# A change to a kernel

A Trainium2 kernel in raw Bass. Each change is traced through the code before it is run; then its result is given, and at the end why.

## The inputs

From the reference program:

~~~python
kernel_name = 'mk_flamingo_gated_d4_seqx_r8_42c45b'
~~~

The reference program's inputs, by name, type and shape:

~~~text
x: float32 [32, 128, 128]
ctx_1024: float32 [32, 128, 128]
mask_Bx1x1xS2_ik0: int32 [32, 1, 1, 128]
mask_1x1xSxS2_ff0: float32 [1, 1, 128, 128]
g_xattn: float32 [4]
g_ffn: float32 [4]
L0_xattn_Wq: float32 [128, 128]
L0_xattn_bq: float32 [128]
L0_xattn_Wk: float32 [128, 128]
L0_xattn_bk: float32 [128]
L0_xattn_Wv: float32 [128, 128]
L0_xattn_bv: float32 [128]
L0_xattn_Wo: float32 [128, 128]
L0_xattn_bo: float32 [128]
L0_ffn_router_w: float32 [8, 128]
L0_ffn_router_b: float32 [8]
L0_ffn_expert_weights: float32 [8, 128, 128]
L1_xattn_w_q: float32 [1024, 128]
L1_xattn_w_k: float32 [1024, 128]
L1_xattn_w_v: float32 [1024, 128]
L1_xattn_w_o: float32 [128, 1024]
L1_ffn_Wr: float32 [128, 8]
L1_ffn_W1: float32 [8, 128, 512]
L1_ffn_b1: float32 [8, 512]
L1_ffn_W2: float32 [8, 512, 128]
L1_ffn_b2: float32 [8, 128]
L2_xattn_Wq: float32 [128, 128]
L2_xattn_bq: float32 [128]
L2_xattn_Wk: float32 [128, 128]
L2_xattn_bk: float32 [128]
L2_xattn_Wv: float32 [128, 128]
L2_xattn_bv: float32 [128]
L2_xattn_Wo: float32 [128, 128]
L2_xattn_bo: float32 [128]
L2_ffn_rW1: float32 [128, 256]
L2_ffn_rb1: float32 [256]
L2_ffn_rW2: float32 [256, 4]
L2_ffn_rb2: float32 [4]
L2_ffn_We1: float32 [4, 128, 512]
L2_ffn_be1: float32 [4, 512]
L2_ffn_We2: float32 [4, 512, 128]
L2_ffn_be2: float32 [4, 128]
L3_xattn_Wq: float32 [128, 128]
L3_xattn_bq: float32 [128]
L3_xattn_Wk: float32 [128, 128]
L3_xattn_bk: float32 [128]
L3_xattn_Wv: float32 [8, 8]
L3_xattn_bv: float32 [8]
L3_xattn_Wo: float32 [128, 8]
L3_xattn_bo: float32 [128]
L3_ffn_w1: float32 [512, 128]
L3_ffn_conv_w: float32 [512, 1, 3]
L3_ffn_conv_b: float32 [512]
L3_ffn_w2: float32 [128, 512]
~~~

## The kernel

This version passes the check below. Parts that the changes do not touch are left out, as marked.

~~~python
import numpy as np
import concourse.bass as bass
from concourse import mybir
from contextlib import ExitStack
F32 = mybir.dt.float32
BF16 = mybir.dt.bfloat16
I32 = mybir.dt.int32
ALU = mybir.AluOpType
ACT = mybir.ActivationFunctionType
X_AXIS = mybir.AxisListType.X
NB, S, D = 32, 128, 128
NP = NB // 2
P = 128
H = 16
DK = D // H
# ... lines 16 to 20 left out
def wait(eng, sem, value):
    if isinstance(value, int) and value <= 0:
        return
    eng.wait_ge(sem, value)
# ... lines 25 to 32 left out
def pairs(eng, body, n=NB):
    for b in (0, 1):
        body(b, b, 0)
    with eng.Fori(1, n // 2) as i:
        for u in range(2):
            body(i * 2 + u, u, i)
def ahead(eng, first, second, n=NB, lead=1):
    for b in range(lead):
        first(b, b)
    for b in (0, 1):
        first(b + lead, (b + lead) % 2)
        second(b, b)
    with eng.Fori(1, n // 2 - 1) as i:
        for u in range(2):
            first(i * 2 + (u + lead), (u + lead) % 2)
            second(i * 2 + u, u)
    for b in (n - 2, n - 1):
        if b + lead < n:
            first(b + lead, (b + lead) % 2)
        second(b, b % 2)
# ... lines 53 to 61 left out
def cols(t, b, n):
    return t[:, bass.ds(b * n, n)]
def keep_clock(nc, st, bank, n):
    for _ in range(n):
        nc.tensor.matmul(bank, st.identb[:, :], st.own_rows[:, 0:4, :].rearrange("p b k -> p (b k)"), start=True, stop=True)
class Loads:
    def __init__(self, nc, name):
        self.sem, self.total = nc.alloc_semaphore(f"loaded_{name}"), 0
# ... lines 70 to 72 left out
def weight_tiles(nc, st, sb):
    st.small = {}
# ... lines 75 to 77 left out
        st.small[layer] = dict(w_q=tile("w_q", [P, D]), w_k=tile("w_k", [P, D]), w_v=tile("w_v", [P, D]),
                               w_o=tile("w_o", [P, D]),
                               b_q=tile("b_q", [P, 1]), b_k=tile("b_k", [P, 1]), b_v=tile("b_v", [P, D]),
                               b_o=tile("b_o", [P, D]))
    shared = sb("early_weights_or_value_parts", [P, 3 * GB * QUADS * (4 * 32 + DK)])
    st.v_parts = shared[:, :].bitcast(BF16).rearrange("p (s u k) -> p s u k", s=3, k=4 * 32 + DK)
    st.wide = {n: shared[:, i * H * DKW:(i + 1) * H * DKW] for i, n in enumerate(("w_q", "w_k", "w_v", "w_o"))}
    st.linear = dict(w_e=shared[:, 4 * H * DKW:4 * H * DKW + 8 * D].rearrange("p (e d) -> p e d", d=D), w_r=sb("w_r_f0", [P, 8]),
                     b_r=sb("b_r_f0", [P, 8]))
    st.wide["w_o"] = st.wide["w_o"].rearrange("p (c n) -> p c n", n=D)
    st.capacity = dict(w_r=sb("w_r_f1", [P, 8]), b1=sb("b1_f1", [P, 8, 4]), b2=sb("b2_f1", [P, 8]))
# ... lines 89 to 95 stand in the diff
                   conv_b=sb("conv_b_f3", [P, 512]), w_tap=spare[:, 2560:4096].rearrange("p (k h) -> p k h", k=3),
                   w2_int=sb("w2_int_f3", [P, 4, D], BF16),
                   bias3=sb("bias3_f3", [P, 512], BF16), out_scale=sb("out_scale_f3", [P, 1]))
    st.loads = {n: Loads(nc, n) for n in ("attn0", "linear", "wide", "capacity", "attn2", "gelu", "attn3", "conv")}
def load_small(st, arg, eng, layer):
    pre, t, load = f"L{layer}_xattn_", st.small[layer], st.loads[f"attn{layer}"]
# ... lines 102 to 106 left out
    if layer == 3:
        for h in range(H):
            own = slice(h * DK, (h + 1) * DK)
            load(eng, t["w_v"][own, own], arg[pre + "Wv"])
# ... lines 111 to 153 left out
def setup(nc, st, arg):
    with ExitStack() as ctx:
        def sem(n):
            return nc.alloc_semaphore(n)
# ... lines 158 to 170 left out
        def _(pool):
# ... lines 172 to 190 left out
            own = st.own_rows[:, :, :].rearrange("p b (j g e) -> p b j g e", j=4, g=4)
# ... lines 192 to 196 left out
            for half in range(2):
# ... lines 198 to 201 left out
                rows = slice(half * 64, half * 64 + 64)
# ... lines 203 to 219 left out
def norm_scalars(nc, st, ctx, tag):
    chain, var_ready, std_ready, rstd_ready = (nc.alloc_semaphore(f"{n}_{tag}")
                                               for n in ("ln_chain", "ln_var", "ln_std", "ln_rstd"))
    s6 = st.stats[:, :].rearrange("p (b s) -> p b s", s=6)
    def on_vector(dve):
        link = Chain(dve, chain)
# ... lines 226 to 235 left out
        nc.vector.reciprocal(st.rstd[:, :], st.ln_tmp[:, :]).then_inc(rstd_ready, 1)
# ... lines 237 to 258 left out
def attention_small(nc, st, arg, layer, mask=None, select=False):
    GW = GB * S
    KV0, TQ0 = (3, NG) if select else (EARLY, 2)
    with ExitStack() as ctx:
        def sb(n, shape, dt=F32):
            return ctx.enter_context(nc.sbuf_tensor(f"{n}_{layer}", shape, dt))
        def ps(n, width, dt=F32):
            return ctx.enter_context(nc.psum_tensor(f"{n}_{layer}", [P, width], dt))
        def sem(n):
            return nc.alloc_semaphore(f"{n}_{layer}")
# ... lines 269 to 275 left out
        spare = st.early_spare if layer == 3 else st.conv_spare
# ... lines 277 to 297 left out
            both, dense = sb("both", [P, DENSE, 2, 2, S]), sb("dense", [P, DENSE, 2, 2, S])
# ... lines 299 to 324 left out
        gate = st.tanh_g[:, layer:layer + 1]
        scale = 1.0 / np.sqrt(float(DK))
        tiled = mask == "pairs"
# ... lines 328 to 366 left out
        def gather_heads(eng, i, batches=(0, 1), halves=(0, 1)):
            eng.wait_ge(s["both_done"], 2 * i + batches[-1] + 1)
            wait(eng, s["heads_ready"], 2 * (i - DENSE + 1))
            own = slice(batches[0], batches[-1] + 1)
            for half in halves:
                rows = slice(64 * half, 64 * half + 64)
# ... lines 373 to 455 left out
                p.tensor_copy(high, neg).then_inc(s["split"], 1)
                pool.wait_ge(s["split"], 3 * b + 1)
                p.tensor_tensor(left, neg, high, ALU.subtract).then_inc(s["split"], 1)
                pool.wait_ge(s["split"], 3 * b + 2)
                p.tensor_copy(mid, left).then_inc(s["split"], 1)
# ... lines 461 to 492 left out
        def _(pe):
# ... lines 494 to 547 left out
            def score_heads(to, still, moving, b, pair, stop):
                at = slice(b % GB * S, b % GB * S + S)
                still, moving = still[b // GB % RING], moving[b // GB % RING]
                for j in range(4):
                    for half in range(2):
                        rows = slice(64 * half, 64 * half + 64)
# ... lines 554 to 707 left out
        def _(act):
            ln_scalar(act)
            if mask == "keys":
                rows = arg["key_mask"].rearrange("(b k) -> b k", k=S)
# ... lines 712 to 848 left out
        def _(dve):
# ... lines 850 to 920 left out
            def maximum(b, pair):
                if not real(b):
                    return
                dve.wait_ge(s_done[pair], b + 1)
                wait(dve, s["spread_ready"], b - 1)
                first = 0
                if pair == 1 and turns_rows(b - 1):
                    v.tensor_reduce(neg_max[:, b % 2, 8:12], scores[1][:, lower].rearrange("p (h k) -> p h k", k=S),
                                    axis=X_AXIS, op=ALU.max, negate=True).then_inc(s["max_low"], 1)
                    first = 4
                v.tensor_reduce(neg_max[:, b % 2, 8 * pair + first:8 * pair + 8],
                                scores[pair][:, first * S:].rearrange("p (h k) -> p h k", k=S),
                                axis=X_AXIS, op=ALU.max, negate=True).then_inc(max_done[pair], 1)
            def normalise_heads(b):
                if not real(b):
                    return
                if not select:
# ... lines 938 to 942 left out
                    v.reciprocal(inverse[:, b % 2, :], dense[:, b // 2 % DENSE, 1, b % 2, :]).then_inc(s["inv_done"], 1)
                    return
                dve.wait_ge(s["sums_done"], b + 1)
                v.reciprocal(inverse[:, 0, :], heads[b % 2][:, S:2 * S]).then_inc(s["inv_done"], 1)
                dve.wait_ge(s["inv_done"], b + 1)
                wait(dve, s["y_done"], b - 1)
                v.tensor_tensor(heads_t[:, b % 2, :], heads[b % 2][:, 0:S], inverse[:, 0, :], ALU.mult) \
                    .then_inc(s["heads_ready"], 1)
            def add_result(b):
                if not real(b):
                    return
                dve.wait_ge(s["y_done"], b + 1)
# ... lines 955 to 993 left out
class Feed:
    def __init__(self, nc, st, ctx, tag, banks, rows=None):
        self.nc, self.st, self.banks, self.ring = nc, st, banks, NP if rows is not None else 2
        self.xn = ctx.enter_context(nc.sbuf_tensor(f"xn_{tag}", [P, 2, 2 * D], F32)) if rows is None else rows
        self.xn_t = ctx.enter_context(nc.sbuf_tensor(f"xn_t_{tag}", [P, 2, 2 * S], F32))
        self.xn_done, self.xt_done, self.xnt_done = (
            nc.alloc_semaphore(f"{n}_{tag}") for n in ("xn_done", "xt_done", "xnt_done"))
    def vector(self, dve, p, r, base):
        if self.ring == 2:
            wait(dve, self.xt_done, p + (base - 1))
        self.normalise(p, r).then_inc(self.xn_done, 1)
    def normalise(self, p, r):
        st = self.st
# ... lines 1007 to 1011 left out
    def tensor(self, pe, p, r, base):
        pe.wait_ge(self.xn_done, p + (base + 1))
        wait(pe, self.xnt_done, p + (base - 1))
        for u in range(2):
            last = self.nc.tensor.transpose(self.banks[r % 2][:, u * S:(u + 1) * S], self.xn[:, r, u * D:(u + 1) * D],
                                            self.st.ident[:, :])
        last.then_inc(self.xt_done, 1)
    def scalar(self, act, p, r, base, out=None):
        act.wait_ge(self.xt_done, p + (base + 1))
        self.nc.scalar.activation(self.xn_t[:, r, :] if out is None else out, self.banks[r][:, 0:2 * S], ACT.Copy) \
            .then_inc(self.xnt_done, 1)
class Router:
    def __init__(self, nc, ctx, tag, n_experts):
        self.nc, self.e, self.tag = nc, n_experts, tag
        def sb(n, width):
# ... lines 1027 to 1033 stand in the diff
        return t[:, :].rearrange("p (b e) -> p b e", e=self.e)
    def wide(self):
        return self.top[:, :].unsqueeze(2).to_broadcast([P, NB, self.e])
    def pool(self, pool):
        for e in range(self.e):
            last = self.nc.gpsimd.memset(self.rank[:, e:e + 1], float(self.e - e))
        return last
    def scalar(self, act):
        act.wait_ge(self.shifted, 1)
        self.nc.scalar.activation(self.left[:, :], self.prob[:, :], ACT.Exp).then_inc(self.exp_done, 1)
    def vector(self, dve, link, logits_ps, bias):
        v = self.nc.vector
        prob, left, chosen, hit, wide = self.view(self.prob), self.view(self.left), self.view(self.chosen), \
            self.view(self.hit), self.wide()
        rank = self.rank[:, :].unsqueeze(1).to_broadcast([P, NB, self.e])
        lg = logits_ps[:, 0:NB * self.e].rearrange("p (b e) -> p b e", e=self.e)
        if bias is None:
            link(v.tensor_copy(prob, lg))
        else:
            link(v.tensor_tensor(prob, lg, bias.unsqueeze(1).to_broadcast([P, NB, self.e]), ALU.add))
        link(v.tensor_reduce(self.top[:, :], prob, axis=X_AXIS, op=ALU.max))
        link(v.tensor_tensor(prob, prob, wide, ALU.subtract))
        dve.sem_inc(self.shifted, 1)
        dve.wait_ge(self.exp_done, 1)
        link(v.tensor_reduce(self.top[:, :], left, axis=X_AXIS, op=ALU.add))
        link(v.reciprocal(self.top[:, :], self.top[:, :]))
        link(v.tensor_tensor(prob, left, wide, ALU.mult))
        link(v.tensor_copy(left, prob))
        for k in range(2):
            link(v.tensor_reduce(self.top[:, :], left, axis=X_AXIS, op=ALU.max))
            link(v.tensor_tensor(hit, left, wide, ALU.is_equal))
            link(v.tensor_tensor(hit, hit, rank, ALU.mult))
            link(v.tensor_reduce(self.top[:, :], hit, axis=X_AXIS, op=ALU.max))
            link(v.tensor_tensor(hit, hit, wide, ALU.is_equal))
            if k == 0:
                link(v.tensor_copy(chosen, hit))
                link(v.scalar_tensor_tensor(out=self.left[:, :], in0=self.hit[:, :], scalar=-2.0, in1=self.left[:, :],
                                            op0=ALU.mult, op1=ALU.add))
            else:
                link(v.tensor_tensor(chosen, chosen, hit, ALU.add))
    def choose(self, dve, link, logits_ps, bias):
        v = self.nc.vector
        prob, left, chosen, hit, wide = self.view(self.prob), self.view(self.left), self.view(self.chosen), \
            self.view(self.hit), self.wide()
        rank = self.rank[:, :].unsqueeze(1).to_broadcast([P, NB, self.e])
        lg = logits_ps[:, 0:NB * self.e].rearrange("p (b e) -> p b e", e=self.e)
        if bias is None:
            link(v.tensor_copy(prob, lg))
        else:
            link(v.tensor_tensor(prob, lg, bias.unsqueeze(1).to_broadcast([P, NB, self.e]), ALU.add))
        link(v.tensor_reduce(self.top[:, :], prob, axis=X_AXIS, op=ALU.max))
        link(v.tensor_tensor(prob, prob, wide, ALU.subtract))
        dve.sem_inc(self.shifted, 1)
        link(v.scalar_tensor_tensor(out=hit, in0=prob, scalar=0.0, in1=rank, op0=ALU.is_equal, op1=ALU.mult))
        link(v.tensor_reduce(self.top[:, :], hit, axis=X_AXIS, op=ALU.max))
        link(v.tensor_tensor(chosen, hit, wide, ALU.is_equal))
        dve.wait_ge(self.exp_done, 1)
        link(v.scalar_tensor_tensor(out=self.prob[:, :], in0=self.chosen[:, :], scalar=-2.0, in1=self.left[:, :],
                                    op0=ALU.mult, op1=ALU.add))
        link(v.tensor_reduce(self.top[:, :], prob, axis=X_AXIS, op=ALU.max))
        link(v.tensor_tensor(hit, prob, wide, ALU.is_equal))
        link(v.tensor_tensor(hit, hit, rank, ALU.mult))
        link(v.tensor_reduce(self.top[:, :], hit, axis=X_AXIS, op=ALU.max))
        link(v.tensor_tensor(hit, hit, wide, ALU.is_equal))
        link(v.tensor_tensor(chosen, chosen, hit, ALU.add))
    def share(self, link, out, factor=None):
        v = self.nc.vector
        left, out = self.view(self.left), out[:, :].rearrange("p (b e) -> p b e", e=self.e)
        link(v.tensor_reduce(self.top[:, :], left, axis=X_AXIS, op=ALU.add))
        link(v.reciprocal(self.top[:, :], self.top[:, :]))
        if factor is not None:
            link(v.tensor_scalar(self.top[:, :], self.top[:, :], factor, None, ALU.mult))
        return v.tensor_tensor(out, left, self.wide(), ALU.mult)
def linear_experts(nc, st, arg):
    E, EPS = 8, 1e-10
    with ExitStack() as ctx:
        def sb(n, shape, dt=F32):
            return ctx.enter_context(nc.sbuf_tensor(f"{n}_f0", shape, dt))
        def ps(n):
            return ctx.enter_context(nc.psum_tensor(f"{n}_f0", [P, 512], F32))
        def sem(n):
            return nc.alloc_semaphore(f"{n}_f0")
        w_e, w_r, b_r = st.linear["w_e"], st.linear["w_r"], st.linear["b_r"]
        xn_t_all = sb("xn_t_all", [P, NP * 2 * S])
        z = sb("z", [P, 2, 2, 4 * D])
        bank = [ps(f"bank{i}") for i in range(8)]
        xt_ps, xt_ps2, logits = bank[0], bank[1], bank[2]
        direct = [[bank[4], bank[5]], [bank[0], bank[1]]]
        scaled = [[bank[6], bank[7]], [bank[2], bank[3]]]
        const, logit_done, direct_done, scaled_done, z_done, x_done, weights_done, chain = (
            sem(n) for n in "const logit_done direct_done scaled_done z_done x_done weights_done chain".split())
# ... lines 1125 to 1128 left out
        router = Router(nc, ctx, "f0", E)
# ... lines 1130 to 1137 left out
        def _(pool):
            router.pool(pool).then_inc(const, 1)
# ... lines 1140 to 1156 left out
        def _(pe):
            pe.wait_ge(st.loads["linear"].sem, st.loads["linear"].total)
            def logits_of(p):
# ... lines 1160 to 1163 left out
                last.then_inc(logit_done, 1)
            keep_clock(nc, st, bank[7][:, :], 10)
            feed.tensor(pe, 0, 0, 0)
            for p in range(NP):
                if p + 1 < NP:
                    feed.tensor(pe, p + 1, (p + 1) % 2, 0)
                keep_clock(nc, st, bank[7][:, :], 1)
                logits_of(p)
            def experts(p, r):
                for k, (banks, done) in enumerate(((direct[r], direct_done), (scaled[r], scaled_done))):
                    for u in range(2):
                        if k == 0:
                            wait(pe, summed[u], p * 4 - 4)
                        elif u == 0:
                            wait(pe, z_done, p * 2 - 2)
                        last = nc.tensor.matmul(banks[u][:, :], xn_t_all[:, bass.ds(p * 2 * S + u * S, S)],
# ... lines 1180 to 1187 stand in the diff
            keep_clock(nc, st, bank[4][:, :], 16)
        @block.scalar
        def _(act):
            ln_scalar(act)
            pairs(act, lambda p, r, half: feed.scalar(act, p, r, 0, out=cols(xn_t_all, p, 2 * S)), NP)
            router.scalar(act)
            act.wait_ge(weights_done, 1)
# ... lines 1195 to 1202 left out
            pairs(act, weigh, NP)
        @block.vector
        def _(dve):
            ln_vector(dve)
            link = Chain(dve, chain)
            pairs(dve, lambda p, r, half: feed.vector(dve, p, r, 0), NP)
# ... lines 1209 to 1232 stand in the diff
                for e in range(4):
                    for u in range(2):
                        if e == 0:
                            dve.wait_ge(direct_done, p * 2 + (u + 1))
                        else:
                            dve.wait_ge(summed[u], p * 4 + e)
                        xb = st.x[:, bass.ds(p * 2 * D + u * D, D)]
# ... lines 1240 to 1247 left out
            pairs(dve, add_experts, NP)
            statistics(NP - 1)
def capacity_experts(nc, st, arg):
    E, HID, CAP = 8, 512, int(S / 8 * 1.25)
    WR = 4
    EC, HC, NS = E * CAP, HID // P, NB * CAP
    HALF = NS // 2
    with ExitStack() as ctx:
        def sb(n, shape, dt=F32):
            return ctx.enter_context(nc.sbuf_tensor(f"{n}_f1", shape, dt))
        def ps(n):
            return ctx.enter_context(nc.psum_tensor(f"{n}_f1", [P, 512], F32))
        def sem(n):
            return nc.alloc_semaphore(f"{n}_f1")
# ... lines 1262 to 1286 stand in the diff
                wait(sp, y_done, 2 * (e - WR + 1))
                sp.dma_start(w1[:, e % WR, :], w1_d[e]).then_inc(w_sem[e % WR], 16)
                sp.dma_start(w2[:, e % WR, :, :], w2_d[e].rearrange("(c p) d -> p c d", p=P)).then_inc(w_sem[e % WR], 16)
# ... lines 1290 to 1306 stand in the diff
            def logits_of(p, r):
                keep_clock(nc, st, bank[0][:, :], 1)
                pe.wait_ge(feed.xnt_done, p + 1)
                for u in range(2):
                    last = nc.tensor.matmul(logits[:, bass.ds(p * 2 * E + u * E, E)], feed.xn_t[:, r, u * S:(u + 1) * S],
                                            w_r[:, :], start=True, stop=True)
                last.then_inc(logit_done, 1)
            keep_clock(nc, st, bank[0][:, :], 10)
            feed.tensor(pe, 0, 0, 0)
            for p in range(NP):
# ... lines 1317 to 1327 stand in the diff
                for u in range(2):
                    last = nc.tensor.matmul(bank[r][:, u * EC:(u + 1) * EC], feed.xn[:, p, u * D:(u + 1) * D],
                                            select[:, r, u * EC:(u + 1) * EC], start=True, stop=True)
                last.then_inc(xs_done, 1)
            for p in range(NP):
                gather(p, p % 2)
            pe.wait_ge(xs_copied, NP)
            def hidden_of(e):
                pe.wait_ge(w_sem[e % WR], 32 * (e // WR + 1))
                for c in range(HC):
                    for h in range(2):
                        k = e * 2 * HC + 2 * c + h
                        wait(pe, h_copied, k - 3)
                        nc.tensor.matmul(bank[k % 4][:, 0:HALF], w1[:, e % WR, c * P:(c + 1) * P],
                                         x_slots[:, e, h * HALF:(h + 1) * HALF], start=True, stop=True).then_inc(h_done, 1)
            def result_of(e):
                pe.wait_ge(h_copied, 2 * HC * (e + 1))
                for h in range(2):
                    wait(pe, y_copied, 2 * e + h - 1)
                    for c in range(HC):
                        last = nc.tensor.matmul(bank[4 + h][:, 0:HALF], w2[:, e % WR, c, :],
                                                hidden[:, e % 2, c, h * HALF:(h + 1) * HALF], start=(c == 0), stop=(c == HC - 1))
                    last.then_inc(y_done, 1)
            hidden_of(0)
            for e in range(E):
                if e < E - 1:
# ... lines 1354 to 1368 stand in the diff
                wait(pe, x_scaled, p - 1)
                for u in range(2):
                    for k in range(2):
# ... lines 1372 to 1379 stand in the diff
        def _(act):
            ln_scalar(act)
            def copy_for_logits(p, r, half):
                wait(act, logit_done, p - 1)
                feed.scalar(act, p, r, 0)
            pairs(act, copy_for_logits, NP)
            router.scalar(act)
            def gathered(p, r, half):
                act.wait_ge(xs_done, p + 1)
                nc.scalar.activation(x_slots[:, :, bass.ds(p * 2 * CAP, 2 * CAP)].rearrange("p e (u c) -> p u e c", u=2),
                                     bank[r][:, 0:2 * EC].rearrange("p (u e c) -> p u e c", u=2, c=CAP), ACT.Copy) \
                    .then_inc(xs_copied, 1)
            pairs(act, gathered, NP)
            act.wait_ge(st.loads["capacity"].sem, st.loads["capacity"].total)
            k = 0
            for e in range(E):
                wait(act, y_done, 2 * (e - 1))
                for c in range(HC):
                    for h in range(2):
                        act.wait_ge(h_done, k + 1)
                        nc.scalar.activation(hidden[:, e % 2, c, h * HALF:(h + 1) * HALF], bank[k % 4][:, 0:HALF], ACT.Relu,
                                             bias=b1[:, e, c:c + 1]).then_inc(h_copied, 1)
                        k += 1
            def row_copy(p, r, half):
                act.wait_ge(row_done, p + 1)
                wait(act, out_done, p - 1)
                for u in range(2):
                    nc.scalar.activation(y_rows[:, r, u, :, :].rearrange("p a d -> p (a d)"), bank[2 * r + u][0:EC // 2, 0:2 * P],
                                         ACT.Copy)
                    nc.scalar.activation(scatter[:, r, u, :, :].rearrange("p a d -> p (a d)"),
                                         bank[2 * r + u][0:EC // 2, 2 * P:4 * P], ACT.Copy).then_inc(row_copied, 1)
            pairs(act, row_copy, NP)
        @block.vector
        def _(dve):
            ln_vector(dve)
            link = Chain(dve, chain)
            v = nc.vector
            for p in range(NP):
                feed.vector(dve, p, p, 0)
# ... lines 1419 to 1455 stand in the diff
                v.tensor_tensor(xp, bank[4 + r][:, 0:2 * D], xp, ALU.add).then_inc(x_scaled, 1)
# ... lines 1457 to 1463 stand in the diff
    def sb(n, shape, dt=F32):
        return ctx.enter_context(nc.sbuf_tensor(f"{n}_cw", shape, dt))
    w1, w2, taps, conv_b, w_tap, w2_int, bias3, out_scale = (
        st.conv[n] for n in "w1 w2 taps conv_b w_tap w2_int bias3 out_scale".split())
    part = sb("part", [P, HID], BF16)
    w_sum, w_mean, w_inv = sb("w_sum", [P, 2]), sb("w_mean", [P, 2]), sb("w_inv", [P, 2])
# ... lines 1470 to 1473 left out
    def vector(dve, link):
        v = nc.vector
        dve.wait_ge(st.loads["conv"].sem, st.loads["conv"].total)
        link(v.tensor_reduce(w_sum[:, 0:1], w1[:, :], axis=X_AXIS, op=ALU.add, apply_absolute_value=True))
        link(v.tensor_reduce(w_sum[:, 1:2], w2[:, :], axis=X_AXIS, op=ALU.add, apply_absolute_value=True))
        dve.sem_inc(sums, 1)
        dve.wait_ge(tot_done, 1)
        link(v.tensor_scalar(w_mean[:, :], tot[:, 0:2], 1.0 / (HID * D), 1e-5, ALU.mult, ALU.max))
        link(v.reciprocal(w_inv[:, :], w_mean[:, :]))
        for k, w in enumerate((w1, w2)):
            link(v.tensor_scalar(w[:, :], w[:, :], w_inv[:, k:k + 1], MAGIC, ALU.mult, ALU.add))
            link(v.tensor_scalar(w[:, :], w[:, :], MAGIC - 1.0, MAGIC + 1.0, ALU.max, ALU.min))
        link(v.tensor_scalar(w1[:, :], w1[:, :], MAGIC, w_mean[:, 0:1], ALU.subtract, ALU.mult))
        link(v.tensor_scalar(w2_int[:, :, :].rearrange("p c d -> p (c d)"), w2[:, :], MAGIC, None, ALU.subtract))
        link(v.tensor_tensor(w_tap[:, :, :], taps[:, :, :], w1[:, :].unsqueeze(1).to_broadcast([P, 3, HID]), ALU.mult))
        link(v.tensor_scalar(out_scale[:, :], w_mean[:, 1:2], st.tanh_g[:, 7:8], None, ALU.mult))
        for k in range(3):
            row = st.ident[:, k:k + 1]
            link(v.tensor_copy(part[:, :], conv_b[:, :]))
            if k == 0:
                link(v.tensor_scalar(bias3[:, :], part[:, :], row, None, ALU.mult))
            else:
                link(v.scalar_tensor_tensor(out=bias3[:, :], in0=part[:, :], scalar=row, in1=bias3[:, :],
                                            op0=ALU.mult, op1=ALU.add))
            link(v.tensor_tensor(conv_b[:, :], conv_b[:, :], part[:, :], ALU.subtract))
    return tensor, vector
def gelu_experts(nc, st, arg):
    E, HID, BLK = 4, 512, 4
    HC, NBLK, BT = HID // P, NB // 4, 4 * S
    with ExitStack() as ctx:
        def sb(n, shape, dt=F32):
            return ctx.enter_context(nc.sbuf_tensor(f"{n}_f2", shape, dt))
        def ps(n):
            return ctx.enter_context(nc.psum_tensor(f"{n}_f2", [P, 512], F32))
        def sem(n):
            return nc.alloc_semaphore(f"{n}_f2")
        r_w1, r_w2, r_b1, r_b2, w1, w2, b1, b2 = (st.gelu[n] for n in "r_w1 r_w2 r_b1 r_b2 w1 w2 b1 b2".split())
        loaded, n_loaded = st.loads["gelu"].sem, st.loads["gelu"].total
# ... lines 1512 to 1515 left out
        xt_ps, logits = ps("xt_ps"), ps("logits")
        hb = [ps(f"hb{i}") for i in range(4)]
        yb = [ps("yb0"), ps("yb1")]
        (const, xn_copied, r_done, r_gelu, logit_done, h_done, h_gelu, y_done, y_biased, x_sem, chain) = (
            sem(n) for n in "const xn_copied r_done r_gelu logit_done h_done h_gelu y_done y_biased x_sem chain".split())
        ln_vector, ln_scalar = norm_scalars(nc, st, ctx, "f2")
        feed = Feed(nc, st, ctx, "f2", [xt_ps, yb[1]])
        router = Router(nc, ctx, "f2", E)
# ... lines 1524 to 1529 left out
        def _(pool):
            router.pool(pool).then_inc(const, 1)
        @block.tensor
        def _(pe):
# ... lines 1534 to 1536 left out
            pe.wait_ge(feed.xnt_done, NP)
# ... lines 1538 to 1544 left out
            def router_logits(k, r):
# ... lines 1546 to 1550 left out
                last.then_inc(logit_done, 1)
# ... lines 1552 to 1562 left out
            def hidden_of(k, e):
                m = k * E + e
                for c in range(HC):
                    wait(pe, h_gelu, m * HC + (c + 1 - HC))
                    nc.tensor.matmul(hb[c][:, :], w1[:, e, c * P:(c + 1) * P], cols(xn_all, k, BT),
                                     start=True, stop=True).then_inc(h_done, 1)
            def result_of(k, e):
# ... lines 1570 to 1576 left out
                last.then_inc(y_done, 1)
# ... lines 1578 to 1592 left out
        def _(act):
# ... lines 1594 to 1596 left out
            def router_gelu(k, r):
                act.wait_ge(r_done, k + 1)
                wait(act, logit_done, k - 1)
# ... lines 1600 to 1654 left out
def quantised_conv(nc, st, arg, out):
    HID = 512
    HC = HID // P
# ... lines 1658 to 1660 left out
    with ExitStack() as ctx:
        def sb(n, shape, dt=F32):
            return ctx.enter_context(nc.sbuf_tensor(f"{n}_f3", shape, dt))
        def sem(n):
            return nc.alloc_semaphore(f"{n}_f3")
        def ps(n, dt=F32):
            return ctx.enter_context(nc.psum_tensor(f"{n}_f3", [P, 2048 // (2 if dt == BF16 else 4)], dt))
# ... lines 1668 to 1691 left out
        def quantise_rows(eng, link, first, end):
# ... lines 1693 to 1695 left out
            own = xn_all[:, first * D:end * D]
# ... lines 1697 to 1794 left out
        def _(dve):
# ... lines 1796 to 1799 left out
            def scales(k):
                own = slice(*groups[k])
                link(v.tensor_reduce(amax[:, own], xn_all[:, own.start * D:own.stop * D].rearrange("p (b d) -> p b d", d=D),
                                     axis=X_AXIS, op=ALU.max, apply_absolute_value=True))
# ... lines 1804 to 1820 left out
            def residual(b):
                dve.wait_ge(y_done, b + 1)
                dve.wait_ge(scaled, b + 1)
                xb = cols(st.x, b, D)
                v.scalar_tensor_tensor(out=xb, in0=y_ps[b % 2][:, 0:D], scalar=hout[:, b % 4:b % 4 + 1], in1=xb, op0=ALU.mult,
                                       op1=ALU.add).then_inc(x_done, 1)
# ... lines 1827 to 1843 left out
def attention_wide(nc, st, arg):
    layer, PAIR, OCT = 1, 2 * DKW, 2
    NO, CH = NB * OCT, 4
    with ExitStack() as ctx:
        def sb(n, shape, dt=F32):
            return ctx.enter_context(nc.sbuf_tensor(f"{n}_{layer}", shape, dt))
        def ps(n, width):
            return ctx.enter_context(nc.psum_tensor(f"{n}_{layer}", [P, width], F32))
        def sem(n):
            return nc.alloc_semaphore(f"{n}_{layer}")
# ... lines 1854 to 1869 left out
        gate = st.tanh_g[:, layer:layer + 1]
# ... lines 1871 to 1876 left out
        def kept_count(f):
            group, place = divmod(f, NF)
            own = kept_by[place]
# ... lines 1880 to 1885 left out
        def await_kept(eng, f):
            if f >= 0:
                own, count = kept_count(f)
# ... lines 1889 to 1891 left out
        def rows(h):
            return slice(h * DKW, (h + 1) * DKW)
# ... lines 1894 to 1910 left out
            pe.wait_ge(st.loads["wide"].sem, st.loads["wide"].total)
# ... lines 1912 to 2048 left out
        def _(dve):
# ... lines 2050 to 2081 left out
            def maximum(n):
# ... lines 2083 to 2086 left out
                v.tensor_reduce(neg_max[:, n % 2, :], scores[n % 2][:, :].rearrange("p (h k) -> p h k", k=S),
                                axis=X_AXIS, op=ALU.max, negate=True).then_inc(s["max_done"], 1)
# ... lines 2089 to 2123 left out
def query_selection(nc, st, ctx, b_q, squares, own_heads, norm_ps, turned_ps, rank_ps, dropped):
    def sb(n, shape):
        return ctx.enter_context(nc.sbuf_tensor(f"{n}_sel", shape, F32))
# ... lines 2127 to 2130 left out
    q2_done, norm_done, norm_read, turned_in, turned_out, tie_done, rank_done, chosen, masked, chain = (
        nc.alloc_semaphore(f"{n}_sel") for n in
# ... lines 2133 to 2171 left out
    def start(dve):
# ... lines 2173 to 2175 left out
        for r in range(2):
            last = v.tensor_reduce(own_heads[:, 7 * H:8 * H].rearrange("p (a r j) -> p r a j", a=2, r=2)[:, r],
                                   st.ident[:, 64 * r:64 * r + 64].rearrange("p (d a j) -> p a j d", a=2, j=4),
                                   axis=X_AXIS, op=ALU.add)
# ... lines 2180 to 2182 left out
        link = Chain(dve, chain)
# ... lines 2184 to 2233 left out
def program(nc, arg, out, stages=8):
    st = Persistent()
    with ExitStack() as ctx:
        def sb(n, shape, dt=F32):
            return ctx.enter_context(nc.sbuf_tensor(n, shape, dt))
        st.x = sb("x_state", [P, NB * D])
        st.stats = sb("ln_stats", [P, NB * 6])
        st.mean, st.rstd = sb("ln_mean", [P, NB]), sb("ln_rstd", [P, NB])
        st.ln_tmp, st.ln_var = sb("ln_tmp", [P, NB]), sb("ln_var", [P, NB])
        st.ident, st.identb = sb("ident", [P, P]), sb("identb", [P, P], BF16)
        st.ones, st.tri = sb("ones", [P, P]), sb("tri", [P, P])
        st.row0, st.causal, st.causal_swapped = (sb(n, [P, P], BF16) for n in ("row0", "causal", "causal_swapped"))
        st.ident32 = sb("ident32", [P, 32])
        st.gates, st.tanh_g = sb("gates", [P, 8]), sb("tanh_g", [P, 8])
        st.v_pad, st.ones_pad = sb("v_pad", [P, 2, QUADS * APART]), sb("ones_pad", [P, 32 + 3 * DK], BF16)
        st.spread, st.ones_b = sb("spread", [P, 2, 4 * (S + 1)], BF16), sb("ones_b", [P, P], BF16)
        st.own_rows = sb("own_rows", [P, 8, P], BF16)
# ... lines 2251 to 2317 left out
~~~

## The check

Each version is built for the chip and then run in the instruction-level simulator with its race detector on. The run must end, and the outputs must be finite and agree with the reference within bounds. A version can fail by a data race, a semaphore race, a deadlock, NaN or inf, wrong values, a read of memory that it has not written, or a refusal by the build. The simulator fills memory that was never written with NaN and refuses most reads of bytes that still belong to an earlier tile.

## Change 1, to the kernel above

~~~diff
--- before.py
+++ after.py
@@ -89,7 +89,7 @@
     st.gelu = dict(r_w1=sb("r_w1_f2", [P, 2 * D]), r_w2=sb("r_w2_f2", [P, 2, 4]), r_b1=sb("r_b1_f2", [P, 2]),
                    r_b2=sb("r_b2_f2", [P, 4]), w1=sb("w1_f2", [P, 4, 512]), w2=sb("w2_f2", [P, 4, 4, D]),
                    b1=sb("b1_f2", [P, 16]), b2=sb("b2_f2", [P, 4 * D]))
-    spare = sb("conv_weights_or_copies", [P, 8 * 512])
+    spare = st.spare = sb("conv_weights_or_copies", [P, 8 * 512])
     st.early_spare = shared[:, 0:8 * 512].bitcast(BF16).rearrange("p (n k c) -> p n k c", n=2, k=8)
     st.conv_spare = spare[:, :].bitcast(BF16).rearrange("p (n k c) -> p n k c", n=2, k=8)
     st.conv = dict(w1=spare[:, 0:512], w2=spare[:, 512:1024], taps=spare[:, 1024:2560].rearrange("p (k h) -> p k h", k=3),
@@ -1027,7 +1027,7 @@
             return ctx.enter_context(nc.sbuf_tensor(f"{n}_{tag}", [P, width], F32))
         w = NB * n_experts
         self.prob, self.left, self.chosen, self.hit = (sb(n, w) for n in ("prob", "left", "chosen", "hit"))
-        self.top, self.inv_sum = sb("top", NB), sb("inv_sum", NB)
+        self.top = sb("top", NB)
         self.rank = sb("rank", n_experts)
         self.shifted, self.exp_done = (nc.alloc_semaphore(f"{n}_{tag}") for n in ("shifted", "router_exp"))
     def view(self, t):
@@ -1180,8 +1180,8 @@
                                                 w_e[:, 4 * k:4 * k + 4, :].rearrange("p e d -> p (e d)"),
                                                 start=True, stop=True)
                         last.then_inc(done, 1)
-            keep_clock(nc, st, bank[7][:, :], 6)
-            pe.wait_ge(router.shifted, 1)
+            keep_clock(nc, st, bank[7][:, :], 44)
+            pe.wait_ge(weights_done, 1)
             for p in range(NP):
                 experts(p, p % 2)
             pe.wait_ge(summed[0], 4 * (NP - 1))
@@ -1209,24 +1209,21 @@
             dve.wait_ge(const, 1)
             dve.wait_ge(st.loads["linear"].sem, st.loads["linear"].total)
             dve.wait_ge(logit_done, NP)
-            router.choose(dve, link, logits, b_r[:, :])
+            router.vector(dve, link, logits, b_r[:, :])
             v, top, wide = nc.vector, router.top, router.wide()
-            wv, share, pair, total = router.view(w), router.inv_sum, st.ln_var, st.ln_tmp
+            wv = router.view(w)
+            link(v.tensor_tensor(w[:, :], router.prob[:, :], router.chosen[:, :], ALU.mult))
             link(v.tensor_reduce(top[:, :], wv, axis=X_AXIS, op=ALU.add))
-            link(v.reciprocal(share[:, :], top[:, :]))
-            link(v.tensor_tensor(w[:, :], w[:, :], router.chosen[:, :], ALU.mult))
-            link(v.tensor_reduce(pair[:, :], wv, axis=X_AXIS, op=ALU.add))
-            link(v.tensor_tensor(pair[:, :], pair[:, :], share[:, :], ALU.mult))
-            link(v.tensor_scalar(total[:, :], pair[:, :], EPS, None, ALU.add))
-            link(v.reciprocal(total[:, :], total[:, :]))
-            link(v.tensor_tensor(pair[:, :], pair[:, :], total[:, :], ALU.mult))
-            link(v.tensor_tensor(total[:, :], total[:, :], share[:, :], ALU.mult))
-            link(v.tensor_scalar(share[:, :], pair[:, :], EPS, 1.0, ALU.mult, ALU.add))
-            link(v.tensor_scalar(top[:, :], pair[:, :], EPS, None, ALU.max))
+            link(v.tensor_scalar(top[:, :], top[:, :], EPS, None, ALU.add))
             link(v.reciprocal(top[:, :], top[:, :]))
-            link(v.tensor_tensor(top[:, :], top[:, :], share[:, :], ALU.mult))
-            link(v.scalar_tensor_tensor(out=top[:, :], in0=top[:, :], scalar=st.tanh_g[:, 4:5], in1=total[:, :],
-                                        op0=ALU.mult, op1=ALU.mult))
+            link(v.tensor_tensor(wv, wv, wide, ALU.mult))
+            link(v.tensor_reduce(top[:, :], wv, axis=X_AXIS, op=ALU.add))
+            s1 = st.ln_tmp
+            link(v.tensor_scalar(s1[:, :], top[:, :], EPS, 1.0, ALU.mult, ALU.add))
+            link(v.tensor_scalar(top[:, :], top[:, :], EPS, None, ALU.max))
+            link(v.reciprocal(top[:, :], top[:, :]))
+            link(v.tensor_tensor(top[:, :], top[:, :], s1[:, :], ALU.mult))
+            link(v.tensor_scalar(top[:, :], top[:, :], st.tanh_g[:, 4:5], None, ALU.mult))
             link(v.tensor_tensor(wv, wv, wide, ALU.mult))
             dve.sem_inc(weights_done, 1)
             def add_experts(p, r, half):
@@ -1262,25 +1259,25 @@
         w_r, b1, b2, iota = st.capacity["w_r"], st.capacity["b1"], st.capacity["b2"], sb("iota", [P, CAP])
         w1, w2 = sb("w1", [P, WR, HID]), sb("w2", [P, WR, HC, D])
         slot, gate = sb("slot", [P, NB * E]), sb("gate", [P, NB * E])
-        chosen_sum = sb("chosen_sum", [P, NB * E])
-        select, select_g = sb("select", [P, 2, 2 * EC]), sb("select_g", [P, 2, 2 * EC])
+        select, gated_rest = sb("select", [P, 2, 2 * EC]), sb("gated_rest", [P, 4, 2 * EC])
         x_slots = sb("x_slots", [P, E, NS])
         y_slots = sb("y_slots", [P, NB, E, CAP])
-        y_pair = sb("y_pair", [P, 2, 2 * EC])
         hidden = sb("hidden", [P, 2, HC, NS])
         scatter, y_rows = sb("scatter", [EC // 2, 2, 2, 2, P]), sb("y_rows", [EC // 2, 2, 2, 2, D])
         xt_ps, logits = ps("xt_ps"), ps("logits")
         bank = [ps(f"bank{i}") for i in range(6)]
-        (const, logit_done, sel_done, xs_done, xs_copied, h_done, h_copied, y_done, y_copied, yb_done,
+        (const, logit_done, sel_done, xs_done, xs_copied, h_done, h_copied, y_done, y_copied,
          row_done, row_copied, selg_done, out_done, x_scaled, chain, count_done) = (
             sem(n) for n in "const logit_done sel_done xs_done xs_copied h_done h_copied y_done y_copied "
-            "yb_done row_done row_copied selg_done out_done x_scaled chain count_done".split())
+            "row_done row_copied selg_done out_done x_scaled chain count_done".split())
         w_sem = [sem(f"w_ring{i}") for i in range(WR)]
         ln_vector, ln_scalar = norm_scalars(nc, st, ctx, "f1")
         feed = Feed(nc, st, ctx, "f1", [xt_ps, bank[4]], rows=hidden[:, :, :, :].rearrange("p r c s -> p (r c s)")[:, 0:NP * 2 * D].rearrange("p (n k) -> p n k", n=NP))
         router = Router(nc, ctx, "f1", E)
         block = ctx.enter_context(nc.Block())
         w1_d, w2_d = arg["L1_ffn_W1"], arg["L1_ffn_W2"]
+        def gated(p):
+            return st.spare[:, p * 2 * EC:(p + 1) * 2 * EC] if p < NP - 4 else gated_rest[:, p - (NP - 4), :]
         @block.sync
         def _(sp):
             for e in range(E):
@@ -1290,17 +1287,11 @@
         @block.gpsimd
         def _(pool):
             for c in range(CAP):
-                nc.gpsimd.memset(iota[:, c:c + 1], float(c))
+                nc.gpsimd.memset(iota[:, c:c + 1], float(c + 1))
             router.pool(pool).then_inc(const, 1)
-            def pair_copy(p, r, half):
-                wait(pool, row_done, p - 1)
-                nc.gpsimd.tensor_copy(y_pair[:, r, :], y_slots[:, bass.ds(p * 2, 2), :, :].rearrange("p u e c -> p (u e c)")) \
-                    .then_inc(yb_done, 1)
             pool.wait_ge(y_copied, 2)
             for part in range(3):
                 nc.gpsimd.memset(st.v_parts[:, part, :, :], 0.0)
-            pool.wait_ge(y_copied, 2 * E)
-            pairs(pool, pair_copy, NP)
         @block.tensor
         def _(pe):
             pe.wait_ge(st.loads["capacity"].sem, st.loads["capacity"].total)
@@ -1317,11 +1308,11 @@
                 if p + 1 < NP:
                     feed.tensor(pe, p + 1, p + 1, 0)
                 logits_of(p, p % 2)
-            keep_clock(nc, st, bank[0][:, :], 24)
+            keep_clock(nc, st, bank[0][:, :], 14)
             pe.wait_ge(count_done, 1)
             nc.tensor.matmul(bank[5][:, 0:NB * E], st.tri[:, :], router.chosen[:, :], start=True, stop=True) \
                 .then_inc(count_done, 1)
-            keep_clock(nc, st, bank[0][:, :], 14)
+            keep_clock(nc, st, bank[0][:, :], 4)
             def gather(p, r):
                 pe.wait_ge(sel_done, p + 1)
                 wait(pe, xs_copied, p - 1)
@@ -1354,15 +1345,16 @@
                     hidden_of(e + 1)
                 result_of(e)
             def rows(p, r):
-                pe.wait_ge(yb_done, p + 1)
+                pe.wait_ge(y_copied, 2 * E - 1 if p < NP // 2 else 2 * E)
                 pe.wait_ge(selg_done, p + 1)
                 wait(pe, row_copied, 2 * p - 2)
                 for u in range(2):
                     out = bank[2 * r + u]
                     for k in range(2):
                         part = slice((2 * u + k) * EC // 2, (2 * u + k + 1) * EC // 2)
-                        nc.tensor.transpose(out[0:EC // 2, k * P:(k + 1) * P], y_pair[:, r, part], st.ident[:, :])
-                        last = nc.tensor.transpose(out[0:EC // 2, (2 + k) * P:(3 + k) * P], select_g[:, r, part], st.ident[:, :])
+                        nc.tensor.transpose(out[0:EC // 2, k * P:(k + 1) * P],
+                                            y_slots[:, 2 * p + u, 4 * k:4 * k + 4, :].rearrange("p e c -> p (e c)"), st.ident[:, :])
+                        last = nc.tensor.transpose(out[0:EC // 2, (2 + k) * P:(3 + k) * P], gated(p)[:, part], st.ident[:, :])
                 last.then_inc(row_done, 1)
             def scatter_back(p, r):
                 pe.wait_ge(row_copied, 2 * p + 2)
@@ -1372,8 +1364,11 @@
                         last = nc.tensor.matmul(bank[4 + r][:, u * D:(u + 1) * D], scatter[:, r, u, k, :],
                                                 y_rows[:, r, u, k, :], start=(k == 0), stop=(k == 1))
                 last.then_inc(out_done, 1)
-            pe.wait_ge(y_copied, 2 * E)
-            ahead(pe, rows, scatter_back, NP)
+            rows(0, 0)
+            for p in range(NP):
+                if p + 1 < NP:
+                    rows(p + 1, (p + 1) % 2)
+                scatter_back(p, p % 2)
             pe.wait_ge(row_copied, 2 * NP)
             keep_clock(nc, st, bank[0][:, :], 12)
         @block.scalar
@@ -1419,37 +1414,34 @@
             dve.wait_ge(const, 1)
             dve.wait_ge(st.loads["capacity"].sem, st.loads["capacity"].total)
             dve.wait_ge(logit_done, NP)
-            router.vector(dve, link, logits, None)
+            router.choose(dve, link, logits, None)
             dve.sem_inc(count_done, 1)
             dve.wait_ge(count_done, 2)
-            link(v.tensor_scalar(slot[:, :], bank[5][:, 0:NB * E], float(CAP), None, ALU.is_lt))
-            link(v.tensor_tensor(gate[:, :], slot[:, :], router.chosen[:, :], ALU.mult))
-            link(v.tensor_scalar(chosen_sum[:, :], bank[5][:, 0:NB * E], 1.0, None, ALU.add))
-            link(v.tensor_tensor(slot[:, :], chosen_sum[:, :], gate[:, :], ALU.mult))
-            link(v.tensor_scalar(slot[:, :], slot[:, :], -1.0, None, ALU.add))
-            link(v.tensor_tensor(gate[:, :], gate[:, :], router.prob[:, :], ALU.mult))
-            link(v.tensor_scalar(gate[:, :], gate[:, :], st.tanh_g[:, 5:6], None, ALU.mult))
-            def selection(p, r):
-                return v.tensor_tensor(select[:, r, :].rearrange("p (e c) -> p e c", c=CAP),
+            link(v.scalar_tensor_tensor(out=slot[:, :], in0=bank[5][:, 0:NB * E], scalar=1.0, in1=router.chosen[:, :],
+                                        op0=ALU.add, op1=ALU.mult))
+            def selection(p, out):
+                return v.tensor_tensor(out.rearrange("p (e c) -> p e c", c=CAP),
                                        cols(slot, p, 2 * E).unsqueeze(2).to_broadcast([P, 2 * E, CAP]),
                                        iota[:, :].unsqueeze(1).to_broadcast([P, 2 * E, CAP]), ALU.is_equal)
             def gather_feed(p, r, half):
                 wait(dve, xs_done, p - 1)
-                selection(p, r).then_inc(sel_done, 1)
+                selection(p, select[:, r, :]).then_inc(sel_done, 1)
             pairs(dve, gather_feed, NP)
+            link(router.share(link, gate, st.tanh_g[:, 5:6]))
+            def gated_selection(p):
+                selection(p, gated(p)).then_inc(sel_done, 1)
+                dve.wait_ge(sel_done, p + (NP + 1))
+                own = gated(p).rearrange("p (e c) -> p e c", c=CAP)
+                v.tensor_tensor(own, own, cols(gate, p, 2 * E).unsqueeze(2).to_broadcast([P, 2 * E, CAP]),
+                                ALU.mult).then_inc(selg_done, 1)
             for e in range(E):
+                for h in range(2):
+                    gated_selection(2 * e + h)
                 for h in range(2):
                     dve.wait_ge(y_done, 2 * e + h + 1)
                     v.tensor_scalar(y_slots[:, h * NB // 2:(h + 1) * NB // 2, e, :],
                                     bank[4 + h][:, 0:HALF].rearrange("p (b c) -> p b c", c=CAP), b2[:, e:e + 1], None,
                                     ALU.add).then_inc(y_copied, 1)
-            def gated_selection(p, r):
-                wait(dve, row_done, p - 1)
-                selection(p, r).then_inc(sel_done, 1)
-                dve.wait_ge(sel_done, p + (NP + 1))
-                v.tensor_tensor(select_g[:, r, :].rearrange("p (e c) -> p e c", c=CAP),
-                                select[:, r, :].rearrange("p (e c) -> p e c", c=CAP),
-                                cols(gate, p, 2 * E).unsqueeze(2).to_broadcast([P, 2 * E, CAP]), ALU.mult).then_inc(selg_done, 1)
             def residual(p, r):
                 dve.wait_ge(out_done, p + 1)
                 xp = cols(st.x, p, 2 * D)
@@ -1457,7 +1449,8 @@
                 dve.wait_ge(x_scaled, p + 1)
                 for u in range(2):
                     v.bn_stats(st.stats[:, bass.ds(p * 12 + u * 6, 6)], st.x[:, bass.ds(p * 2 * D + u * D, D)])
-            ahead(dve, gated_selection, residual, NP, lead=2)
+            for p in range(NP):
+                residual(p, p % 2)
 MAGIC = 1.5 * 2.0 ** 23
 def conv_weights(nc, st, ctx, tot):
     HID = 512
~~~

### Trace

1. The diff, hunk by hunk.
 - `spare` also becomes `st.spare`, [P, 4096] F32. `Router` loses `inv_sum`.
 - Linear experts, PE: `keep_clock` on bank[7] goes from 6 to 44, and the wait on `router.shifted` becomes a wait on `weights_done`.
 - Linear experts, DVE: `choose` becomes `vector`, and the weight arithmetic is rewritten over `w`, `top`, `st.ln_tmp`.
 - Capacity buffers: `chosen_sum`, `select_g`, `y_pair`, `yb_done` go; `gated_rest` [P,4,320] and `gated(p)` come.
 - Capacity Pool: iota becomes c+1, and `pair_copy` goes.
 - Capacity PE: two `keep_clock` counts change; `rows` reads `y_slots` and `gated(p)` directly under a new `y_copied` wait; `pe.wait_ge(y_copied, 2 * E)` goes; `ahead` becomes a static loop.
 - Capacity DVE: `choose`, a fused slot, `share`, gated selections moved into the expert loop, and a plain residual loop.

2. Linear experts, values. `router.vector` leaves softmax in `prob` and a 0/1 mask in `chosen`. The new `w = prob * chosen` writes `w` before `wv` is reduced. Then sum, add EPS, reciprocal, scale, second sum S; then (S·EPS+1)/max(S,EPS)·tanh. The old code formed the same factor from `pair` and `total`. Every step goes through `link`. The declaration of `w` is left out, but it is written here first. The algebra agrees.

3. Linear experts, ordering. DVE does `sem_inc(weights_done, 1)` after the last link, and ACT already waits for 1. Does the later PE wait make a cycle? DVE before that point needs `logit_done` NP and `exp_done`; PE has issued all logits before the wait. No cycle. `scaled[1][0]` is bank[2], the logits bank, and `weights_done` comes after the logits read, so it is a stronger guard than `shifted`.

4. `inv_sum`: the printed `share`, `choose` and `vector` use only `top`. Gelu's router lines are left out, so a use there is unseen.

5. Slots. CAP = int(20.0) = 20, EC = 160. Old slot was (count+1)·kept−1 against iota 0..19. New slot is (count+1)·chosen against 1..20. Count 0 gives 1, matching c=0; count 19 gives 20, matching c=19; count 20 gives 21, no match; unchosen gives 0, no match. Equal. The operation has one PSUM input (bank[5]) and one SBUF input, which VectorE allows.

6. Gate. `choose` never writes `left`, so it holds the exponentials; `share` gives left/sum·tanh. It is not masked by capacity, but it multiplies the one-hot selection, which is zero for dropped tokens. `gate` is linked before its first read.

7. `gated(p)`: for p=0..11 columns 320p..320p+320, ending at 3840 of 4096; p=12..15 use `gated_rest` indices 0..3. There are sixteen distinct buffers, so dropping the `row_done` wait in `gated_selection` loses no write-after-read guard. The read back waits for `sel_done` p+17, the 17th to 32nd increments. Does `spare` carry something live? `conv_spare` serves the `attention_small` layers other than 3, so layer 2 can overwrite it afterwards; the conv load time is left out. Space: +1280 words against −640−640−256−32, a reduction.

8. `rows`, read of `y_slots`. Batch 2p+u, experts 4k..4k+3, 20 slots: 80 columns, the same order as the old `(u e c)` part. DVE increments run e, then h; value 15 is e=7,h=0, so batches 0..15 are complete, and p=0..7 reads batches 0..15. For p=8 the wait is 16. DVE meanwhile writes batches 16..31, which is disjoint. This read is sound.

9. `rows`, PSUM banks 0..3. Hidden activations used bank[k%4]. `result_of(7)` has PE wait for `h_copied` 64, all of them, before `rows(0)`. Reuse for p=2 waits `row_copied` 2, two increments per p. Closed.

10. `scatter_back`, PSUM banks. It writes `bank[4 + r][:, u * D:(u + 1) * D]`, columns 0..255. The same banks hold the expert results: DVE reads `bank[4 + h][:, 0:HALF]`, 320 columns. bank[4] of e=7 is read by increment 15, bank[5] by increment 16. The deleted `pe.wait_ge(y_copied, 2 * E)` covered both before. What covers them now?
 - PE order: rows(0), rows(1), scatter(0), rows(2), scatter(1), rows(3), scatter(2), and so on; rows(8) is the first to wait for 16.
 - scatter(0) writes bank[4]; rows(0) waited for `y_copied` 15. Ordered.
 - scatter(1) writes bank[5]. Its waits are `row_copied` 4 and `wait(pe, x_scaled, p - 1)` with value 0, which returns at once. rows(2) just before it needs `y_copied` 15, `selg_done` 3 and `row_copied` 2. None is increment 16.

11. Can another engine carry that order? `row_copied` 4 comes from ACT, whose `row_copy(1)` waits `row_done` 2 (PE) and `out_done` 0, which is skipped. ACT's earlier waits in its expert loop are on PE's `h_done` and `y_done`. `selg_done` reaches 16 before DVE's two e=7 bias adds, so it says nothing of the second one. `x_scaled` 1 does imply increment 16, since `residual(0)` follows on DVE, but it is first waited for by scatter(2). `result_of(7)`, h=1 waited only for `y_copied` 14. No path exists from the DVE read of bank[5] to PE's scatter(1) write.

12. Does the likely time gap help? Transposes and ACT copies lie between, but they order nothing against DVE. The Trainium skill's PSUM page states that engines touching one bank and quadrant at once are not arbitrated and raise a collision, and that PSUM must be semaphore-guarded by bank. Here even columns 0..255 are the same bytes.

13. Other places. `scatter` and `y_rows` reuse is held by ACT's `out_done` p−1. The residual reads bank[4+r] after `out_done` p+1, and scatter(p) for p≥2 waits `x_scaled` p−1, which frees that bank. Pool's `v_parts` memset keeps its own wait. For a deadlock: DVE never waits for `row_done` now, and PE's waits on `y_copied` and `selg_done` are met by earlier DVE work. No hang.

14. Weighing: values agree and no cycle exists. The one fault is the unordered pair on bank[5]: DVE's e=7,h=1 bias add against PE's scatter matmul for p=1. It is missing from every schedule's ordering, so the race detector should report it. The remaining doubt is whether the detector reports an unordered pair that the simulated times keep apart. Forecast: a data race in PSUM.

Verdict before the run: it fails with a data race (chance of passing: 17 in 100).

### Result

The version failed with a data race.

~~~text
PsumBankConflict: PSUM bank conflict (core 0): PE WRITE(bank5_f1) and the earlier DVE READ(bank5_f1) both use PSUM bank 7, partitions 0-31, and nothing orders them: the earlier instruction is DVE instruction #1156 and engine PE is only synchronized with DVE instructions through #1155.
Prior Instruction I-14109 : DVE TensorScalarPtr wait:S[y_done_f1]>=16 out=[dt.float32@y_slots_f1_set+2700:[[5120, 128], [160, 16], [1, 20]]] in=[dt.float32@bank5_f1_set:[[512, 128], [1, 320]], dt.float32@b2_f1_set+7:[[8, 128], [1, 1]]] op0=AluOpType.add reverse0=False op1=AluOpType.bypass reverse1=False apply_transpose=False is_tensor_scalar_addr=False is_scalar_tensor_tensor=False is_tensor_tensor_scan=False negate_second_output=False  update:S[y_copied_f1]++1
Current Instruction I-13422 :  PE Matmult wait:S[row_copied_f1]>=4 out=[dt.float32@bank5_f1_set:[[512, 128], [1, 128]]] in=[dt.float32@y_rows_f1_set+512:[[1024, 80], [1, 128]], dt.float32@scatter_f1_set+512:[[1024, 80], [1, 128]]] start_tensor_calc=True stop_tensor_calc=False tile_size=(128, 128) tile_position=(0, 0) 
~~~

## Trying a fix

Steps 10 and 11 found this: DVE's read of `bank5_f1`, `y_done_f1` >= 16, is bias add e=7, h=1; PE's write, `row_copied_f1` >= 4, is scatter p=1. A repair needs PE to await that read's `y_copied` 16; `scatter_back` names the bank, so rows stay early.

~~~diff
--- before.py
+++ after.py
@@ -1358,4 +1358,5 @@
                 last.then_inc(row_done, 1)
             def scatter_back(p, r):
+                pe.wait_ge(y_copied, 2 * E - 1 + r)
                 pe.wait_ge(row_copied, 2 * p + 2)
                 wait(pe, x_scaled, p - 1)
~~~

Increment 15 follows the last bias read of `bank[4]` and 16 that of `bank[5]`, so `2 * E - 1 + r` guards exactly `bank[4 + r]`. DVE reaches both increments from `y_done` 15 and 16, which PE raises before any scatter, so no cycle arises, and no buffer grows. The doubt left is a second fault that the first hid, for example in the left-out users of `spare`; a pass is likely. Chance of passing: 90 in 100.

The patched version passed the check.

The run confirms the repair in the simulator; the patched version was not run on a chip. The patch cures the fault: PE now waits for DVE's last bias read of the bank that it overwrites. Of the scatters it newly holds only `scatter_back(1, 1)`, since increment 15 is already awaited by `rows(0, 0)` and later scatters follow through `x_scaled`. The rows for p = 0 to 2 and `scatter_back(0, 0)` may still run before increment 16. The try's "rows stay early" missed `rows(3, 1)`: the change let it run before increment 16, but PE issues it after `scatter_back(1, 1)`, so it now follows that increment. The forecast's worry over `spare` rested on left-out lines. No other hunk was tested alone.

## Why change 1 failed

The deciding rule is that two engines on one PSUM bank and quadrant need an order between them; it comes from the message and the Trainium skill's PSUM page. Before the change, the wait for `2 * E` ahead of the scatter loop protected both banks. On a chip nothing orders the pair either: simultaneous access raises a collision, and an early write would replace results not yet read. Whether timing would hide it was not run.

The trace in hindsight. Steps 10 and 11 decided it, and both hold. Step 7 closed the disjointness of the sixteen buffers by count, but the time of the conv load into `spare` and attention layer 2's use of it rested on left-out lines; step 2's declaration of `w` and step 4's gelu use of `inv_sum` are likewise unseen. The first result shows that the detector reports this unordered pair; it does not show whether the simulated times kept the two apart, which was the doubt in step 14. The patched version, which adds only one wait, also supports in the simulator the values, the shared `spare` and the absence of deadlock.

To carry over. When a wait ahead of a loop is weakened or removed, list every buffer and PSUM bank that the loop reads or writes. For the last conflicting use of each by another engine, which in PSUM is any use of the same bank and quadrant, find the wait, direct or through a third engine, that still orders it before the loop's use.
